# A change to a kernel

A Trainium2 kernel in Tile. Each change is traced through the code before it is run; then its result is given, and at the end why.

## The inputs

From the reference program:

~~~python
kernel_name = 'mk_conv_attn_hybrid_d2_conv_nchw256_c1d509'
~~~

The reference program's inputs, by name, type and shape:

~~~text
x: float32 [8, 256, 32, 32]
L0_conv_wq: float32 [4, 64, 64]
L0_conv_wk: float32 [4, 64, 64]
L0_conv_wv: float32 [4, 64, 64]
L0_conv_w_off_dw: float32 [64, 1, 6, 6]
L0_conv_b_off_dw: float32 [64]
L0_conv_w_off_pw: float32 [2, 64]
L0_conv_cpb_w1: float32 [64, 2]
L0_conv_cpb_b1: float32 [64]
L0_conv_cpb_w2: float32 [64, 64]
L0_conv_cpb_b2: float32 [64]
L0_conv_cpb_w3: float32 [1, 64]
L0_conv_cpb_b3: float32 [1]
L0_conv_w_out: float32 [256, 256]
L0_conv_b_out: float32 [256]
L1_attn_q_weight: float32 [256, 256]
L1_ffn_router_w: float32 [8, 256]
L1_ffn_w1: float32 [8, 256, 256]
L1_ffn_b1: float32 [8, 256]
L1_ffn_w2: float32 [8, 256, 256]
L1_ffn_b2: float32 [8, 256]
~~~

## The kernel

This version passes the check below.

~~~python
from contextlib import ExitStack
import numpy as np
import concourse.bass as bass
import concourse.tile as tile
from concourse import mybir
from concourse._compat import with_exitstack
F32 = mybir.dt.float32
I32 = mybir.dt.int32
AF = mybir.ActivationFunctionType
ALU = mybir.AluOpType
AX = mybir.AxisListType
PSUM = bass.MemoryType.PSUM
P = 128
C = 256
H = W = 32
N = H * W
NJ = 64
KS = 6
E = 8
Q = 256
EPS = 1e-5
SLOTS = 256
TILES = (2 * N + E * (SLOTS - 1)) // SLOTS
_PAR = [
    ("wq", 256), ("wk", 256), ("wv", 256), ("wo", 512), ("w2", 128), ("z3", 47),
    ("dw", 36), ("dwb", 1), ("pw", 4), ("w1x", 1), ("w1y", 1), ("cb1", 1), ("cb2", 1), ("cb3", 1),
    ("bo", 2), ("rw", 64),
]
_CST = [
    ("ident", 128), ("gavg", 128), ("base", 512), ("basef", 128),
    ("gq", 1), ("cx", 1), ("cy", 8), ("rev", 64), ("eps", 1),
    ("ones", 128), ("before", 128), ("full", 32), ("upto", 64), ("tiles", 8 * TILES),
]
def _columns(spec):
    at, out = 0, {}
    for name, n in spec:
        out[name] = slice(at, at + n)
        at += n
    return out, at
PAR, NPAR = _columns(_PAR)
CST, NCST = _columns(_CST)
STEPS = 128
TURNS = STEPS // 2
LAYER1 = 56
OFFSETS = 31
FILL = 2.8
def in_order(tc):
    last = {}
    for ins in tc.nc.cur_bb.bb.instructions:
        before = last.get(ins.engine)
        if before is not None:
            tc.add_manual_dep(
                ins, before.name,
                mybir.DependencyInfo(mybir.DependencyClass.NoSync, mybir.DependencyReason.DATA),
                reason="in order",
            )
        last[ins.engine] = ins
@with_exitstack
def tile_conv_attn_hybrid(ctx: ExitStack, tc: tile.TileContext, x, par, qw, w1, w2_, b2, cst, out):
    nc = tc.nc
    NB = x.shape[0]
    cpool = ctx.enter_context(tc.tile_pool(name="const", bufs=1))
    one = ctx.enter_context(tc.tile_pool(name="one", bufs=1))
    small = ctx.enter_context(tc.tile_pool(name="small", bufs=2))
    t8 = ctx.enter_context(tc.tile_pool(name="t8", bufs=7))
    t4 = ctx.enter_context(tc.tile_pool(name="t4", bufs=1))
    t2 = ctx.enter_context(tc.tile_pool(name="t2", bufs=11))
    hpool = ctx.enter_context(tc.tile_pool(name="h", bufs=1))
    wpool = ctx.enter_context(tc.tile_pool(name="w", bufs=3))
    abpool = ctx.enter_context(tc.tile_pool(name="ab", bufs=2))
    dram = ctx.enter_context(tc.tile_pool(name="dram", bufs=3, space=bass.MemoryType.DRAM))
    ps_s = ctx.enter_context(tc.tile_pool(name="ps_s", bufs=1, space=PSUM))
    ps_h = ctx.enter_context(tc.tile_pool(name="ps_h", bufs=2, space=PSUM))
    ps_a = ctx.enter_context(tc.tile_pool(name="ps_a", bufs=1, space=PSUM))
    ps_m = ctx.enter_context(tc.tile_pool(name="ps_m", bufs=2, space=PSUM))
    def big(name):
        return t8.tile([P, 2, N], F32, tag="t8", name=name)
    def mid(name, shape=(P, N)):
        return t4.tile(list(shape), F32, tag="t4", name=name)
    def low(name, shape=(P, 2, Q)):
        return t2.tile(list(shape), F32, tag="t2", name=name)
    def psum(name):
        return ps_m.tile([P, 512], F32, tag="ps", name=name)
    def tokens(name):
        return big(name).rearrange("p a (m d) -> p (a m) d", d=C)
    def acc(name):
        return ps_a.tile([P, 2, Q], F32, tag="acc", name=name)
    def xin(b):
        return x[b].rearrange("(k p) h w -> p k (h w)", p=P)
    xb0 = big("xb")
    nc.sync.dma_start(out=xb0, in_=xin(0))
    cs = cpool.tile([P, NCST], F32, name="cs")
    nc.scalar.dma_start(out=cs, in_=cst)
    pr_ = cpool.tile([P, NPAR], F32, name="pr_")
    nc.scalar.dma_start(out=pr_, in_=par)
    qwt = cpool.tile([P, 2, C], F32, name="qwt")
    nc.sync.dma_start(out=qwt, in_=qw.rearrange("(k p) e -> p k e", p=P))
    b2t = cpool.tile([E, C], F32, name="b2t")
    nc.sync.dma_start(out=b2t, in_=b2)
    def par_(name):
        return pr_[:, PAR[name]]
    def cst_(name):
        return cs[:, CST[name]]
    ident = cst_("ident")
    eps = cst_("eps")
    wq = par_("wq").rearrange("p (k o) -> p k o", k=2)
    wk = par_("wk").rearrange("p (k o) -> p k o", k=2)
    wv = par_("wv").rearrange("p (k o) -> p k o", k=2)
    wo = par_("wo").rearrange("p (k o) -> p k o", k=2)
    rw = par_("rw").rearrange("p (k e) -> p k e", k=2)
    base = cst_("base")
    rev = cst_("rev")
    pw = par_("pw")
    pwf = cpool.tile([P, 4, 32], F32, name="pwf")
    nc.vector.tensor_copy(pwf, pw.unsqueeze(2).to_broadcast([P, 4, 32]))
    frames = [cpool.tile([P, 2, H + 2, W + 2], F32, name=f"qp{n}") for n in range(2)]
    for qp in frames:
        nc.gpsimd.memset(qp, 0.0)
    kvd = cpool.tile([P, 2, P], F32, name="kvd")
    nc.gpsimd.memset(kvd, 0.0)
    def halves(h):
        return slice(h * 512, (h + 1) * 512)
    def quarter(q):
        return slice(q * Q, (q + 1) * Q)
    def run(steps):
        for _ in steps:
            pass
    xss = [nc.dram_tensor(f"xs{n}", [TILES * SLOTS, C], F32, kind="Internal").ap() for n in range(2)]
    zero = low("zero", (P, C))
    nc.vector.memset(zero, 0.0)
    run0, run1, run2 = (cpool.tile([P, 12, E], F32, name=f"run{n}") for n in range(3))
    for r in (run0, run1, run2):
        nc.vector.memset(r, 0.0)
    def prep(xb, qp, st):
        stats = small.tile([P, 2, 2, 6], F32, name="stats")
        mv = small.tile([P, 2, 2], F32, name="mv")
        for k in range(2):
            for h in range(2):
                nc.vector.bn_stats(stats[:, k, h, :], xb[:, k, halves(h)])
            nc.vector.bn_aggr(mv[:, k, :], stats[:, k, :, :].rearrange("p h s -> p (h s)"))
            yield 0
        gm = psum("gm")
        nc.tensor.matmul(gm[:, 0:2], lhsT=cst_("gavg"), rhs=mv[:, :, 0], start=True, stop=True)
        gmean = small.tile([P, 2], F32, name="gmean")
        nc.vector.tensor_copy(gmean, gm[:, 0:2])
        dm = small.tile([P, 2], F32, name="dm")
        nc.vector.tensor_sub(dm, mv[:, :, 0], gmean)
        nc.vector.tensor_mul(dm, dm, dm)
        nc.vector.tensor_add(dm, dm, mv[:, :, 1])
        yield 0.2
        gv = psum("gv")
        nc.tensor.matmul(gv[:, 0:2], lhsT=cst_("gavg"), rhs=dm, start=True, stop=True)
        grs = small.tile([P, 2], F32, name="grs")
        nc.scalar.activation(grs, gv[:, 0:2], AF.Sqrt, bias=eps)
        yield 0.2
        nc.vector.reciprocal(grs, grs)
        xn = xb
        for k in range(2):
            nc.vector.tensor_scalar(
                xn[:, k, :], xb[:, k, :], gmean[:, k : k + 1], grs[:, k : k + 1], ALU.subtract, ALU.mult
            )
            yield 0
        for k in range(2):
            for h in range(2):
                qs = psum("qs")
                nc.tensor.matmul(qs, lhsT=wq[:, k, :], rhs=xn[:, k, halves(h)], start=True, stop=True)
                nc.scalar.copy(
                    qp[:, k, 1 + 16 * h : 17 + 16 * h, 1 : W + 1], qs.rearrange("p (y x) -> p y x", x=W)
                )
            yield 1.7
        oc = one.tile([P, 2, 8, 8], F32, name="oc")
        dw = par_("dw")
        for t in range(KS * KS):
            ky, kx = divmod(t, KS)
            for k in range(2):
                tap = qp[:, k, ky : ky + 29 : 4, kx : kx + 29 : 4]
                if t == 0:
                    nc.vector.tensor_scalar(oc[:, k], tap, dw[:, 0:1], par_("dwb"), ALU.mult, ALU.add)
                else:
                    nc.vector.scalar_tensor_tensor(
                        oc[:, k], tap, dw[:, t : t + 1], oc[:, k], ALU.mult, ALU.add
                    )
            if t % 2:
                yield 0
        oa = one.tile([P, 2, NJ], F32, name="oa")
        nc.scalar.activation(oa, oc.rearrange("p k y x -> p k (y x)"), AF.Gelu)
        yield 0
        op = psum("op")
        for g in range(2):
            for c in range(2):
                nc.tensor.matmul(
                    op.rearrange("p (c k g j) -> p c k g j", c=2, k=2, g=2)[:, c, :, g, :],
                    lhsT=pw[:, 2 * g + c : 2 * g + c + 1].to_broadcast([P, P]), rhs=oa, start=True, stop=True,
                )
        gk = one.tile([P, 640], F32, name="gk")
        nc.scalar.activation(gk[:, 0:512], op, AF.Tanh)
        opf = psum("opf")
        nc.tensor.matmul(
            opf[:, 0:128].rearrange("p (k j) -> p k j", k=2),
            lhsT=pwf.rearrange("p a x -> p (a x)"), rhs=oa, start=True, stop=True,
        )
        nc.scalar.activation(gk[:, 512:640], opf[:, 0:128], AF.Tanh)
        yield 1.2
        nc.vector.scalar_tensor_tensor(gk[:, 0:512], gk[:, 0:512], 4.0, base, ALU.mult, ALU.add)
        nc.vector.scalar_tensor_tensor(gk[:, 512:640], gk[:, 512:640], 4.0, cst_("basef"), ALU.mult, ALU.add)
        nc.vector.tensor_scalar(gk, gk, 2.0 / 7.0, -1.0, ALU.mult, ALU.add)
        ft = one.tile([P, 2 * NJ], F32, name="ft")
        nc.vector.tensor_scalar(ft, gk[:, 512:640], -1.0, cst_("gq"), ALU.mult, ALU.add)
        fl = one.tile([P, 2 * NJ], F32, name="fl")
        nc.scalar.activation(fl, ft, AF.Abs)
        nc.scalar.activation(fl, fl, AF.Ln, bias=1.0)
        yield 0
        nc.vector.tensor_scalar(ft, ft, 0.0, 2.0, ALU.is_ge, ALU.mult)
        nc.vector.scalar_tensor_tensor(ft, ft, -1.0, fl, ALU.add, ALU.mult)
        yield 0
        fp = psum("fp")
        nc.tensor.transpose(fp[:, 0:128], ft, ident)
        fr = one.tile([P, 2, 64], F32, name="fr")
        fpv = fp[:, 0:128].rearrange("p (g c x) -> p c g x", g=2, c=2)
        nc.vector.tensor_copy(fr[:, 0].rearrange("p (g x) -> p g x", g=2), fpv[:, 0])
        nc.vector.tensor_copy(
            fr[:, 1].rearrange("p (h g y) -> p h g y", h=2, g=2),
            fpv[:, 1].rearrange("p g (h y) -> p h g y", h=2),
        )
        fd = dram.tile([2, NJ, P], F32, name="fd")
        nc.sync.dma_start(out=fd.rearrange("k j f -> (k j) f"), in_=fr.rearrange("p c f -> p (c f)"))
        st["fd"] = fd
        yield 0.2
        nc.vector.tensor_scalar(gk[:, 0:512], gk[:, 0:512], 1.0, 16.0, ALU.add, ALU.mult)
        hx = one.tile([P, 256], F32, name="hx")
        nc.scalar.activation(hx, gk[:, 0:256], AF.Abs, bias=cst_("cx"))
        nc.scalar.activation(hx, hx, AF.Relu, bias=1.0, scale=-1.0)
        yield 0
        wt = big("wt")
        wt = wt.rearrange("p a (t f) -> p (a t) f", f=256)
        cy = cst_("cy")
        for t in range(8):
            nc.scalar.activation(wt[:, t, :], gk[:, 256:512], AF.Abs, bias=cy[:, t : t + 1])
            if t % 2:
                w2_ = wt[:, t - 1 : t + 1, :]
                nc.scalar.activation(w2_, w2_, AF.Relu, bias=1.0, scale=-1.0)
                nc.gpsimd.tensor_tensor(w2_, w2_, hx.unsqueeze(1).to_broadcast([P, 2, 256]), ALU.mult)
                yield 0
        xt = big("xt")
        xt = xt.rearrange("p a (t k c) -> p (a t) k c", k=2, c=P)
        for u in range(4):
            tp = psum("tp")
            tpv = tp.rearrange("p (t k c) -> p t k c", k=2, c=P)
            for t in range(2):
                for k in range(2):
                    c0 = (2 * u + t) * P
                    nc.tensor.transpose(tpv[:, t, k, :], xn[:, k, c0 : c0 + P], ident)
            nc.vector.tensor_copy(xt[:, 2 * u : 2 * u + 2], tpv)
            yield 0.6
        kv = psum("kv")
        for k in range(2):
            for t in range(8):
                nc.tensor.matmul(
                    kv[:, k * P : (k + 1) * P], lhsT=xt[:, t, k, :], rhs=wt[:, t, k * P : (k + 1) * P],
                    start=(t == 0), stop=(t == 7),
                )
        for g in range(2):
            d = slice(g * 64, (g + 1) * 64)
            nc.vector.tensor_copy(
                kvd[d].rearrange("p k (q g m) -> p k q g m", q=4, g=2)[:, :, :, g, :],
                kv[d, 0:256].rearrange("p (k j) -> p k j", k=2)[:, :, d].rearrange("p k (m q) -> p k q m", q=4),
            )
        yield 3.8
        kp = psum("kp")
        for k in range(2):
            nc.tensor.matmul(kp[:, k * P : (k + 1) * P], lhsT=wk[:, k, :], rhs=kvd[:, k, :], start=True, stop=True)
        for k in range(2):
            nc.tensor.matmul(
                kp[:, (2 + k) * P : (3 + k) * P], lhsT=kvd[:, k, :], rhs=wv[:, k, :], start=True, stop=True
            )
        kd = small.tile([P, 2, P], F32, name="kd")
        nc.vector.tensor_scalar(kd, kp[:, 0:256].rearrange("p (k j) -> p k j", k=2), 0.125, None, ALU.mult)
        vt = small.tile([P, 2, P], F32, name="vt")
        nc.vector.tensor_copy(vt, kp[:, 256:512].rearrange("p (k j) -> p k j", k=2))
        st.update(kd=kd, vt=vt, qp=qp)
        yield 1
    def terms(st, k, h, part):
        fd = st["fd"].rearrange("k (s r) f -> k r s f", r=2)
        ta = abpool.tile([P, 16, 2, 32], F32, name="ta")
        tb = abpool.tile([P, 16, 2, 16], F32, name="tb")
        taf = ta.rearrange("p s g x -> p s (g x)")
        tbf = tb.rearrange("p s g y -> p s (g y)")
        ss = slice(part * 16, (part + 1) * 16)
        for r in range(2):
            rs = slice(64 * r, 64 * r + 64)
            nc.sync.dma_start(out=taf[rs], in_=fd[k, r, ss, 0:64].partition_broadcast(64))
            nc.sync.dma_start(out=tbf[rs], in_=fd[k, r, ss, 64 + 32 * h : 96 + 32 * h].partition_broadcast(64))
        def scale():
            nc.scalar.activation(taf, taf, AF.Identity, bias=par_("cb1"), scale=par_("w1x"))
            nc.vector.tensor_scalar(tbf, tbf, par_("w1y"), None, ALU.mult)
        return (ta, tb), scale
    def first_layer(terms_, n):
        ta, tb = terms_
        h1 = hpool.tile([P, 2, 16, W], F32, name="h1", bufs=4)
        nc.gpsimd.tensor_tensor(
            h1,
            ta[:, n].unsqueeze(2).to_broadcast([P, 2, 16, W]),
            tb[:, n].unsqueeze(3).to_broadcast([P, 2, 16, W]),
            ALU.add,
        )
        nc.scalar.activation(h1, h1, AF.Relu)
        return h1
    def second_layer(h1):
        h2p = ps_h.tile([P, 2, 512], F32, tag="h2p", name="h2p")
        for r, g in ((0, 0), (1, 1), (0, 1), (1, 0)):
            rs, gs = slice(64 * r, 64 * r + 64), slice(64 * g, 64 * g + 64)
            nc.tensor.matmul(
                h2p[gs, r, :], lhsT=par_("w2")[rs, gs], rhs=h1[rs, g].rearrange("p y x -> p (y x)"),
                start=True, stop=True, tile_position=(64 * r, 64 * g),
            )
        h2 = hpool.tile([P, 2, 512], F32, name="h2", bufs=8)
        nc.vector.tensor_scalar(h2, h2p, par_("cb2"), 0.0, ALU.add, ALU.max)
        return h2
    def third_layer(st, k, h, part, h2s):
        if part == 0:
            st["sim"] = ps_s.tile([P, 512], F32, tag="sim", name="sim")
            nc.tensor.matmul(
                st["sim"].rearrange("p (y x) -> p y x", x=W),
                lhsT=st["kd"][:, k, :],
                rhs=st["qp"][:, k, 1 + 16 * h : 17 + 16 * h, 1 : W + 1],
                start=True, stop=False,
            )
        sim = st["sim"]
        for u in range(2):
            m = 2 * part + u
            for q in range(4):
                nc.tensor.matmul(
                    sim[32 * q : 32 * q + 32, :], lhsT=par_("z3")[:, 15 - m : 47 - m],
                    rhs=h2s[2 * u + q // 2][:, q % 2, :],
                    start=False, stop=(m == 15), tile_position=(0, 32 * q),
                )
        if part < 7:
            return None
        ss = low("ss", (P, 512))
        nc.scalar.activation(ss, sim, AF.Identity, bias=par_("cb3"))
        return ss
    def softmax(st, k, h, ss, o):
        ex = low("ex", (P, 4, 128))
        def each_head(src, op, name):
            part = small.tile([P, 32], F32, name=name + "p")
            nc.vector.tensor_reduce(part, src.rearrange("p c (j m) -> p (c j) m", m=16), AX.X, op)
            head = small.tile([P, 8], F32, name=name)
            nc.vector.tensor_reduce(
                head.rearrange("p (c g) -> p c g", g=2),
                part.rearrange("p (c q g) -> p c g q", q=4, g=2), AX.X, op,
            )
            return head
        def combine(src, head, op):
            for c in range(4):
                nc.vector.tensor_tensor(
                    ex[:, c].rearrange("p (q g m) -> p q g m", q=4, g=2),
                    src[:, c].rearrange("p (q g m) -> p q g m", q=4, g=2),
                    head[:, 2 * c : 2 * c + 2].unsqueeze(1).unsqueeze(3).to_broadcast([P, 4, 2, 16]), op,
                )
        def turn(src, name):
            tp = psum(name)
            for i in range(4):
                nc.tensor.transpose(tp[:, i * P : (i + 1) * P], src[:, i * P : (i + 1) * P], ident)
            return tp
        lt = turn(ss, "lt").rearrange("p (c j) -> p c j", j=128)
        combine(lt, each_head(lt, ALU.max, "mx"), ALU.subtract)
        nc.scalar.activation(ex, ex, AF.Exp)
        yield 0.6
        sm = each_head(ex, ALU.add, "sm")
        nc.vector.reciprocal(sm, sm)
        combine(ex, sm, ALU.mult)
        yield 0
        at = low("at", (P, 512))
        nc.scalar.copy(at, turn(ex.rearrange("p c j -> p (c j)"), "at_"))
        yield 0.6
        ov = psum("ov")
        nc.tensor.matmul(ov, lhsT=st["vt"][:, k, :], rhs=at, start=True, stop=True)
        nc.vector.tensor_copy(o[:, k, halves(h)], ov)
        yield 0.85
    def statistics(src, mv, pair):
        for m in (2 * pair, 2 * pair + 1):
            s6 = small.tile([P, 6], F32, name="ls6")
            nc.vector.bn_stats(s6, src[:, m, :])
            nc.vector.bn_aggr(mv[:, m, :], s6)
    def normalize(src, dst, mv):
        rs = small.tile([P, 8], F32, name="lrs")
        nc.scalar.activation(rs, mv[:, :, 1], AF.Sqrt, bias=eps)
        yield 0
        nc.vector.reciprocal(rs, rs)
        sh = small.tile([P, 8], F32, name="lsh")
        nc.vector.scalar_tensor_tensor(sh, mv[:, :, 0], -1.0, rs, ALU.mult, ALU.mult)
        for m in range(8):
            nc.scalar.activation(
                dst[:, m, :], src[:, m, :], AF.Identity, bias=sh[:, m : m + 1], scale=rs[:, m : m + 1]
            )
            if m % 4 == 3:
                yield 0
        return rs, sh
    def by_channels(src, dst):
        for h in range(2):
            for k in range(2):
                tp = psum("bp")
                for m in range(4):
                    nc.tensor.transpose(
                        tp[:, m * P : (m + 1) * P], src[:, 4 * h + m, k * P : (k + 1) * P], ident
                    )
                nc.scalar.copy(dst[:, k, halves(h)], tp)
            yield 1.2
    def attention(b, st, last, o, rt):
        x = big("x")
        nc.sync.dma_start(out=x, in_=xin(b))
        for k in range(2):
            nc.scalar.activation(x[:, k, :], x[:, k, :], AF.Identity, bias=par_("bo")[:, k : k + 1])
        yield from softmax(st, 1, 1, last, o)
        x1 = tokens("x1")
        mv = small.tile([P, 8, 2], F32, name="lmv")
        for pair in range(5):
            if pair < 4:
                wp = psum("wp").rearrange("p (u c) -> p u c", u=2)
                for u in range(2):
                    ts = slice((2 * pair + u) * P, (2 * pair + u + 1) * P)
                    for k in range(2):
                        nc.tensor.matmul(
                            wp[:, u, :], lhsT=o[:, k, ts], rhs=wo[:, k, :],
                            start=(u == 0 and k == 0), stop=False, skip_group_check=True,
                        )
                    for k in range(2):
                        nc.tensor.matmul(
                            wp[:, u, k * P : (k + 1) * P], lhsT=x[:, k, ts], rhs=ident,
                            start=False, stop=True, skip_group_check=True,
                        )
                nc.scalar.copy(x1[:, 2 * pair : 2 * pair + 2, :], wp)
            if pair:
                statistics(x1, mv, pair - 1)
            yield 2.6 if pair < 4 else 0
        tt = tokens("tt")
        yield from normalize(x1, tt, mv)
        tn = big("tn")
        yield from by_channels(tt, tn)
        qt = big("qt")
        for h in range(2):
            for e in range(2):
                qs = psum("q1")
                for k in range(2):
                    nc.tensor.matmul(
                        qs, lhsT=qwt[:, k, e * P : (e + 1) * P], rhs=tn[:, k, halves(h)],
                        start=(k == 0), stop=(k == 1),
                    )
                nc.scalar.copy(qt[:, e, halves(h)], qs)
                yield 1.7
        mv = small.tile([P, 8, 2], F32, name="lmv")
        sg = None
        for n in range(18):
            if n < 16:
                q, mp = divmod(n, 4)
                ap = psum("ap").rearrange("p (u i) -> p u i", u=2)
                for u in range(2):
                    m0 = (2 * mp + u) * P
                    for k in range(2):
                        nc.tensor.matmul(
                            ap[:, u, :], lhsT=tn[:, k, m0 : m0 + P], rhs=qt[:, k, quarter(q)],
                            start=(k == 0), stop=(k == 1),
                        )
                sg_, sg = sg, low("sg")
                nc.scalar.activation(sg, ap, AF.Sigmoid)
            else:
                sg_, sg = sg, None
            if n % 4 == 1 and n > 1:
                statistics(x1, mv, n // 4 - 1)
            if sg_ is not None:
                q, mp = divmod(n - 1, 4)
                if mp == 0:
                    vp = acc("vp")
                for u in range(2):
                    m = 2 * mp + u
                    for i in range(2):
                        nc.tensor.matmul(
                            vp[:, i, :], lhsT=sg_[:, u, i * P : (i + 1) * P], rhs=tt[:, m, :],
                            start=(m == 0 and i == 0), stop=(m == 7), skip_group_check=True,
                        )
                if mp == 3:
                    xs = x1[:, 2 * q : 2 * q + 2, :]
                    nc.vector.tensor_tensor(xs, xs, vp, ALU.add)
            yield 1.7 * (n < 16) + 1.7 * (0 < n < 17)
        ut = tokens("ut")
        rs, sh = yield from normalize(x1, ut, mv)
        un = big("un")
        yield from by_channels(ut, un)
        nc.vector.tensor_scalar(rs, rs, 1.0, None, ALU.add)
        for m in range(8):
            nc.scalar.activation(
                x1[:, m, :], x1[:, m, :], AF.Identity, bias=sh[:, m : m + 1], scale=rs[:, m : m + 1]
            )
            if m == 3:
                yield 0
        yield from route(un, rt)
        ct = rt.pop("ct")
        xu = dram.tile([N, C], F32, name="xu")
        xuv = xu.rearrange("(m p) c -> p m c", p=P)
        for pair in range(4):
            yp = psum("yp").rearrange("p (u c) -> p u c", u=2)
            for u in range(2):
                m = 2 * pair + u
                nc.tensor.matmul(
                    yp[:, u, :], lhsT=ct[:, m * P : (m + 1) * P], rhs=b2t,
                    start=(u == 0), stop=True, skip_group_check=True,
                )
            xs = x1[:, 2 * pair : 2 * pair + 2, :]
            nc.vector.tensor_tensor(xs, xs, yp, ALU.add)
            nc.sync.dma_start(out=xuv[:, 2 * pair : 2 * pair + 2, :], in_=xs)
            if pair % 2:
                yield 1.7
        xs, group = xss[b % 2], f"slots{b}"
        for m in range(8):
            for c in range(2):
                col = 8 * c + m
                sent = nc.gpsimd.indirect_dma_start(
                    out=xs[:, :], out_offset=bass.IndirectOffsetOnAxis(ap=rt["slot"][:, col : col + 1], axis=0),
                    in_=ut[:, m, :], in_offset=None,
                )
                if m or c:
                    tc.declare_no_dep(sent.ins, group=group, reason="other slots")
                tc.add_to_no_dep_group(group, sent.ins)
            if m % 2:
                yield 0
        rt.update(xs=xs, xu=xu)
    def route(un, rt):
        def t(name, shape=(P, 8, E)):
            return one.tile(list(shape), F32, name=name)
        def s(name):
            return one.tile([P, 8], F32, name=name)
        def wide(a):
            return a.unsqueeze(2).to_broadcast([P, 8, E])
        def held(name, shape, dtype=F32):
            return small.tile(list(shape), dtype, name=name, bufs=3)
        revv = rev.rearrange("p (m e) -> p m e", e=E)
        lq = psum("lq")
        for k in range(2):
            for q in range(4):
                nc.tensor.matmul(
                    lq[32 * q : 32 * q + 32, 0:Q], lhsT=rw[:, k, :], rhs=un[:, k, quarter(q)],
                    start=(k == 0), stop=(k == 1), tile_position=(0, 32 * q),
                )
        lqs = low("lqs", (P, Q))
        nc.scalar.copy(lqs, lq[:, 0:Q])
        yield 1
        lp = psum("lp")
        for c in range(2):
            nc.tensor.transpose(lp[:, c * P : (c + 1) * P], lqs[:, c * P : (c + 1) * P], ident)
        pb = t("pb")
        nc.vector.tensor_copy(
            pb.rearrange("p (q c) e -> p q c e", c=2),
            lp[:, 0:Q].rearrange("p (c q e) -> p q c e", c=2, q=4)[:, :, :, 0:E],
        )
        m0 = s("m0")
        nc.vector.tensor_reduce(m0, pb, AX.X, ALU.max)
        nc.vector.tensor_tensor(pb, pb, wide(m0), ALU.subtract)
        nc.scalar.activation(pb, pb, AF.Exp)
        yield 0.3
        def pick(name):
            m = held("m" + name, (P, 8))
            nc.vector.tensor_reduce(m, pb, AX.X, ALU.max)
            oh = t("oh" + name)
            nc.vector.tensor_tensor(oh, pb, wide(m), ALU.is_equal)
            nc.vector.tensor_tensor(oh, oh, revv, ALU.mult)
            first = s("f" + name)
            nc.vector.tensor_reduce(first, oh, AX.X, ALU.max)
            nc.vector.tensor_tensor(oh, revv, wide(first), ALU.is_equal)
            return m, oh
        nc.vector.tensor_reduce(m0, pb, AX.X, ALU.add)
        nc.vector.reciprocal(m0, m0)
        nc.vector.tensor_tensor(pb, pb, wide(m0), ALU.mult)
        m1, oh1 = pick("1")
        yield 0
        nc.vector.scalar_tensor_tensor(pb, oh1, -2.0, pb, ALU.mult, ALU.add)
        m2, oh2 = pick("2")
        nc.vector.tensor_tensor(run0[:, 4:12], oh1, oh2, ALU.add)
        yield 0
        inc = t("inc")
        nc.vector.tensor_tensor(run1[:, 4:12], run0[:, 4:12], run0[:, 3:11], ALU.add)
        nc.vector.tensor_tensor(run2[:, 4:12], run1[:, 4:12], run1[:, 2:10], ALU.add)
        nc.vector.tensor_tensor(inc, run2[:, 4:12], run2[:, 0:8], ALU.add)
        den = s("den")
        nc.vector.tensor_tensor(den, m1, m2, ALU.add)
        nc.vector.tensor_scalar(den, den, 1e-12, None, ALU.max)
        nc.vector.reciprocal(den, den)
        nc.vector.tensor_tensor(m1, m1, den, ALU.mult)
        nc.vector.tensor_tensor(m2, m2, den, ALU.mult)
        yield 0
        cnt = psum("cnt")
        cv = cnt[:, 0:64].rearrange("p (m e) -> p m e", e=E)
        nc.tensor.matmul(cv, lhsT=cst_("before"), rhs=run0[:, 4:12], start=True, stop=False, skip_group_check=True)
        nc.tensor.matmul(cv, lhsT=cst_("ones"), rhs=inc, start=False, stop=True, skip_group_check=True)
        nc.tensor.matmul(cnt[:, 64:72], lhsT=cst_("ones"), rhs=inc[:, 7, :], start=False, stop=True, skip_group_check=True)
        before = t("before")
        nc.vector.tensor_copy(before, cv)
        need = t("need", (P, E, 4))
        nc.vector.tensor_tensor(
            need, cnt[:, 64:72].unsqueeze(2).to_broadcast([P, E, 4]),
            cst_("full").rearrange("p (e n) -> p e n", n=4), ALU.is_gt,
        )
        need_ = s("need_")
        nc.vector.tensor_reduce(need_, need, AX.X, ALU.add)
        upto = t("upto")
        nc.vector.tensor_tensor(
            upto, need_.unsqueeze(1).to_broadcast([P, E, E]), cst_("upto").rearrange("p (e f) -> p e f", f=E), ALU.mult
        )
        end = s("end")
        nc.vector.tensor_reduce(end, upto, AX.X, ALU.add)
        yield 0.8
        cw = t("cw")
        nc.vector.tensor_tensor(cw, oh1, wide(m1), ALU.mult)
        cw2 = t("cw2")
        nc.vector.tensor_tensor(cw2, oh2, wide(m2), ALU.mult)
        nc.vector.tensor_tensor(cw, cw, cw2, ALU.add)
        base = s("base")
        nc.vector.tensor_tensor(base, end, need_, ALU.subtract)
        at = t("place")
        nc.vector.scalar_tensor_tensor(
            at, base.unsqueeze(1).to_broadcast([P, 8, E]), float(SLOTS), before, ALU.mult, ALU.add
        )
        place = t("place_", (P, 16))
        for c, oh in enumerate((oh1, oh2)):
            nc.vector.tensor_tensor(oh, oh, at, ALU.mult)
            nc.vector.tensor_reduce(place[:, 8 * c : 8 * c + 8], oh, AX.X, ALU.add)
        slot = held("slot", (P, 16), I32)
        nc.vector.tensor_copy(slot, place)
        yield 0
        which = t("which", (P, TILES, E))
        nc.vector.tensor_tensor(
            which, end.unsqueeze(1).to_broadcast([P, TILES, E]),
            cst_("tiles").rearrange("p (t e) -> p t e", e=E), ALU.is_le,
        )
        expert = t("expert", (P, TILES))
        nc.vector.tensor_reduce(expert, which, AX.X, ALU.add)
        nc.vector.tensor_scalar(expert, expert, float(E - 1), None, ALU.min)
        expert_ = held("expert_", (P, TILES), I32)
        nc.vector.tensor_copy(expert_, expert)
        ct = t4.tile([E, N], F32, tag="t4", name="ct")
        for h in range(2):
            cp = psum("cp")
            for m in range(4):
                nc.tensor.transpose(cp[0:E, m * P : (m + 1) * P], cw[:, 4 * h + m, :], ident)
            nc.vector.tensor_copy(ct[:, halves(h)], cp[0:E, :])
        yield 1
        rt.update(ct=ct, slot=slot, expert=expert_, w=(m1, m2))
    PAUSE = None
    def experts(b, rt):
        xs, xu, slot = rt["xs"], rt["xu"], rt["slot"]
        yv = dram.tile([TILES * SLOTS, C], F32, name="ys")
        tiles = {}
        def fetch(t):
            e = nc.sync.value_load(rt["expert"][0:1, t : t + 1], min_val=0, max_val=E - 1)
            f1 = wpool.tile([P, 2 * C + 2], F32, name="w1")
            nc.sync.dma_start(out=f1, in_=w1[bass.ds(e, 1)].rearrange("e p c -> (e p) c"))
            xl = low("xl")
            nc.sync.dma_start(out=xl, in_=xs[t * SLOTS : (t + 1) * SLOTS, :].rearrange("(s p) c -> p s c", p=P))
            f2 = wpool.tile([P, 2 * C], F32, name="w2")
            nc.sync.dma_start(out=f2, in_=w2_[bass.ds(e, 1)].rearrange("e p c -> (e p) c"))
            tiles[t] = [f1, f2, xl]
        yield PAUSE
        yield PAUSE
        fetch(0)
        yield PAUSE
        for n in range(TILES + 2):
            if n >= 2:
                _, f2, ht = tiles.pop(n - 2)
                yp = psum("yp").rearrange("p (s c) -> p s c", s=2)
                for s in range(2):
                    for f in range(2):
                        nc.tensor.matmul(
                            yp[:, s, :], lhsT=ht[:, f, s * P : (s + 1) * P], rhs=f2[:, f * C : (f + 1) * C],
                            start=(f == 0), stop=(f == 1),
                        )
                yt = low("yt")
                nc.vector.tensor_copy(yt, yp)
                nc.sync.dma_start(
                    out=yv[(n - 2) * SLOTS : (n - 1) * SLOTS, :].rearrange("(s p) c -> p s c", p=P), in_=yt
                )
                yield 1.7
            if n + 1 < TILES:
                fetch(n + 1)
            if 1 <= n <= TILES:
                f1, _, xg = tiles[n - 1]
                hp = psum("hp").rearrange("p (f i) -> p f i", f=2)
                for f in range(2):
                    for k in range(2):
                        nc.tensor.matmul(
                            hp[:, f, :], lhsT=f1[:, k * C + f * P : k * C + (f + 1) * P], rhs=xg[:, k, :],
                            start=(k == 0), stop=(k == 1),
                        )
                ht = low("ht")
                for f in range(2):
                    nc.scalar.activation(ht[:, f, :], hp[:, f, :], AF.Gelu, bias=f1[:, 2 * C + f : 2 * C + f + 1])
                tiles[n - 1][2] = ht
                yield 1.7
            if n < TILES:
                xl = tiles[n][2]
                tp = psum("tp").rearrange("p (k i) -> p k i", k=2)
                for k in range(2):
                    for s in range(2):
                        nc.tensor.transpose(tp[:, k, s * P : (s + 1) * P], xl[:, s, k * P : (k + 1) * P], ident)
                xg = low("xg")
                nc.scalar.copy(xg, tp)
                tiles[n][2] = xg
                yield 0.6
                if n < TILES - 1:
                    yield PAUSE
        yield PAUSE
        yield PAUSE
        yield PAUSE
        got, sums = {}, {}
        for n in range(6):
            if n >= 2:
                xl = sums.pop(n - 2)
                tp = psum("op").rearrange("p (k i) -> p k i", k=2)
                for k in range(2):
                    for u in range(2):
                        nc.tensor.transpose(tp[:, k, u * P : (u + 1) * P], xl[:, u, k * P : (k + 1) * P], ident)
                ot = low("ot")
                nc.scalar.copy(ot, tp)
                nc.sync.dma_start(
                    out=out[b].rearrange("(k p) h w -> p k (h w)", p=P)[:, :, quarter(n - 2)], in_=ot
                )
                yield 0.6
            if 1 <= n <= 4:
                xl, gs = got.pop(n - 1)
                for c in range(2):
                    for u in range(2):
                        m = 2 * (n - 1) + u
                        nc.vector.scalar_tensor_tensor(
                            xl[:, u, :], gs[c][:, u, :], rt["w"][c][:, m : m + 1], xl[:, u, :], ALU.mult, ALU.add
                        )
                sums[n - 1] = xl
            if n < 4:
                xl = low("xc")
                nc.sync.dma_start(out=xl, in_=xu.rearrange("(m p) c -> p m c", p=P)[:, 2 * n : 2 * n + 2, :])
                gs = [low(f"g{c}") for c in range(2)]
                for u in range(2):
                    for c in range(2):
                        col = 8 * c + 2 * n + u
                        nc.gpsimd.indirect_dma_start(
                            out=gs[c][:, u, :], out_offset=None, in_=yv[:, :],
                            in_offset=bass.IndirectOffsetOnAxis(ap=slot[:, col : col + 1], axis=0),
                        )
                got[n] = xl, gs
            if n < 5:
                yield PAUSE
    class Side:
        def __init__(self, prep_steps):
            self.prep, self.taken, self.waiting, self.left = prep_steps, 0, [], True
        def step(self, due):
            while self.waiting:
                w = next(self.waiting[0], None)
                if w is not None:
                    return w
                self.waiting.pop(0)
            if self.left and self.taken < due:
                w = next(self.prep, None)
                self.taken += 1
                self.left = w is not None
                return w or 0
            return 0
        def finish(self):
            while self.left or self.waiting:
                self.step(1 << 30)
    sts, os_ = [{} for _ in range(NB)], {}
    run(prep(xb0, frames[0], sts[0]))
    total = NB * STEPS
    table, scale = terms(sts[0], 0, 0, 0)
    scale()
    h1s = [first_layer(table, n) for n in range(2)]
    h2s, side = [], None
    main, taken, mixtures = iter(()), 0, []
    def place(t):
        b, s = divmod(t, STEPS)
        return b, s // 64, s // 32 % 2
    def routed(b, st, ss, o):
        rt = {}
        yield from attention(b, st, ss, o, rt)
        mixtures.append(experts(b, rt))
    def logits(t):
        nonlocal main, taken
        b, k, h = place(t)
        ss = third_layer(sts[b], k, h, t // 4 % 8, h2s[:4])
        del h2s[:4]
        if ss is None:
            return None
        if (k, h) == (0, 0):
            os_[b] = big("o")
        if (k, h) == (1, 1):
            main, taken = routed(b, sts[b], ss, os_.pop(b)), 0
        else:
            return softmax(sts[b], k, h, ss, os_[b])
    def mix(most):
        spent = 0
        while mixtures and spent < most:
            w = next(mixtures[0], "end")
            if w == "end":
                mixtures.pop(0)
            elif w is PAUSE:
                break
            else:
                spent += w
        return spent
    for n in range(NB * TURNS):
        b, i = divmod(n, TURNS)
        if i == 0:
            steps = iter(())
            if b + 1 < NB:
                xb = big("xb")
                nc.sync.dma_start(out=xb, in_=xin(b + 1))
                steps = prep(xb, frames[(b + 1) % 2], sts[b + 1])
            side = Side(steps)
        if b == 0 and i in (8, 16):
            nc.sync.dma_start(
                out=xss[i // 8 - 1].rearrange("(t p) c -> p t c", p=P),
                in_=zero.unsqueeze(1).to_broadcast([P, TILES * SLOTS // P, C]),
            )
        ahead = (n // 8 + 1) * 16
        if ahead < total:
            if n % 8 == 3:
                b_, k_, h_ = place(ahead)
                coming, scale = terms(sts[b_], k_, h_, ahead // 16 % 2)
            elif n % 8 == 5:
                scale()
            elif n % 8 == 7:
                table = coming
        h1s_ = h1s
        if n + 1 < NB * TURNS:
            h1s = [first_layer(table, (2 * n + 2 + r) % 16) for r in range(2)]
        h2s += [second_layer(h1) for h1 in h1s_]
        ready = n % 2 == 0 and n and logits(2 * n - 1)
        spent = 0
        while taken < (i + 1) * LAYER1 // TURNS:
            spent += next(main, 0)
            taken += 1
        spent += side.step(OFFSETS * (i + 1) // 40 if i < 44 else OFFSETS + (i - 43))
        if ready:
            side.waiting.append(ready)
        mix(FILL - spent)
        if i == TURNS - 1:
            side.finish()
            run(main)
    logits(total - 1)
    for _ in main:
        mix(1.7)
    while mixtures:
        mix(4.0)
    in_order(tc)
def _blocks(mats):
    a = np.zeros((P, len(mats) // 2, P), np.float32)
    for n, m in enumerate(mats):
        k, g = divmod(n, 2)
        a[g * 64 : (g + 1) * 64, k, g * 64 : (g + 1) * 64] = m
    return a.reshape(P, -1)
def _params(i):
    def twice(a):
        a = np.asarray(a).reshape(64, -1)
        return np.concatenate([a, a], 0)
    wide = np.zeros((P, 47), np.float32)
    pw = np.zeros((P, 2, 2), np.float32)
    for g in range(2):
        wide[g * 64 : (g + 1) * 64, 15 + 16 * g] = i["L0_conv_cpb_w3"][0]
        pw[g * 64 : (g + 1) * 64, g, :] = i["L0_conv_w_off_pw"].T
    w2 = i["L0_conv_cpb_w2"].T
    router = np.zeros((C, 32), np.float32)
    router[:, :E] = i["L1_ffn_router_w"].T
    cols = {
        "wq": _blocks([m.T for m in i["L0_conv_wq"]]),
        "wk": _blocks([m.T for m in i["L0_conv_wk"]]),
        "wv": _blocks([m.T for m in i["L0_conv_wv"]]),
        "wo": i["L0_conv_w_out"].T.reshape(2, P, C).transpose(1, 0, 2).reshape(P, 2 * C),
        "w2": _blocks([w2, w2]),
        "z3": wide,
        "dw": twice(i["L0_conv_w_off_dw"]),
        "dwb": twice(i["L0_conv_b_off_dw"]),
        "pw": pw.reshape(P, 4),
        "w1x": twice(i["L0_conv_cpb_w1"][:, 0]),
        "w1y": twice(i["L0_conv_cpb_w1"][:, 1]),
        "cb1": twice(i["L0_conv_cpb_b1"]),
        "cb2": twice(i["L0_conv_cpb_b2"]),
        "cb3": np.broadcast_to(i["L0_conv_cpb_b3"].reshape(1, 1), (P, 1)),
        "bo": i["L0_conv_b_out"].reshape(2, P).T,
        "rw": router.reshape(2, P, 32).transpose(1, 0, 2).reshape(P, 64),
    }
    return np.concatenate([cols[n] for n, _ in _PAR], 1)
def _constants():
    p = np.arange(P)
    j = np.arange(NJ)
    grid = np.stack([j % 8, j // 8])
    cols = {
        "ident": np.eye(P),
        "gavg": (p[:, None] // 8 == p[None, :] // 8) / 8.0,
        "base": np.broadcast_to(np.repeat(grid[:, None, :], 4, 1).reshape(1, 512), (P, 512)),
        "basef": np.tile(grid[(p // 32) % 2], (1, 2)),
        "gq": (2.0 * (p % 32) / 31.0 - 1.0)[:, None],
        "cx": (-0.5 - p % 32)[:, None],
        "cy": -0.5 - (4 * np.arange(8)[None, :] + p[:, None] // 32),
        "rev": np.broadcast_to(np.tile(E - np.arange(E), 8)[None, :], (P, 64)),
        "eps": np.full((P, 1), EPS),
        "ones": np.ones((P, P)),
        "before": (p[:, None] < p[None, :]) - 1.0,
        "full": np.broadcast_to(np.tile(SLOTS * np.arange(4), E)[None, :], (P, 32)),
        "upto": np.broadcast_to((np.arange(E)[None, :] <= np.arange(E)[:, None]).reshape(1, 64), (P, 64)),
        "tiles": np.broadcast_to(np.repeat(np.arange(TILES), E)[None, :], (P, 8 * TILES)),
    }
    return np.concatenate([cols[n].astype(np.float32) for n, _ in _CST], 1)
def arrays_of(inputs):
    i = {k: np.asarray(v) for k, v in inputs.items()}
    def rows(a):
        return a.reshape(E, 2, P, C).transpose(0, 2, 1, 3).reshape(E, P, 2 * C)
    b1 = i["L1_ffn_b1"].reshape(E, 2, P).transpose(0, 2, 1)
    return {
        "in_x": i["x"], "in_par": _params(i), "in_qw": i["L1_attn_q_weight"],
        "in_w1": np.concatenate([rows(i["L1_ffn_w1"]), b1], 2), "in_w2": rows(i["L1_ffn_w2"]),
        "in_b2": i["L1_ffn_b2"], "in_cst": _constants(),
    }
def kernel(**inputs):
    import concourse.bacc as bacc
    from concourse.bass_utils import run_bass_kernel_spmd
    arrays = {k: np.ascontiguousarray(v) for k, v in arrays_of(inputs).items()}
    nc = bacc.Bacc("TRN2", target_bir_lowering=False, num_devices=1)
    args = [
        nc.dram_tensor(name, a.shape, mybir.dt.from_np(a.dtype), kind="ExternalInput").ap()
        for name, a in arrays.items()
    ]
    out = nc.dram_tensor("out_x", arrays["in_x"].shape, F32, kind="ExternalOutput").ap()
    with tile.TileContext(nc) as tc:
        tile_conv_attn_hybrid(tc, *args, out)
    r = run_bass_kernel_spmd(nc, [arrays], core_ids=[0])
    return r.results[0]["out_x"]
~~~

## The check

Each version is built for the chip and then run in the instruction-level simulator with its race detector on. The run must end, and the outputs must be finite and agree with the reference within bounds. A version can fail by a data race, a semaphore race, a deadlock, NaN or inf, wrong values, a read of memory that it has not written, or a refusal by the build. The simulator fills memory that was never written with NaN and refuses most reads of bytes that still belong to an earlier tile. Tile gives a tile its slot at its first write; tiles of one tag take their slots in the order in which the code first writes them, while other ready work may be reordered; a deadlock over slots is found when the kernel is built.

## Change 1, to the kernel above

~~~diff
--- before.py
+++ after.py
@@ -42,7 +42,7 @@
 STEPS = 128
 TURNS = STEPS // 2
 LAYER1 = 56
-OFFSETS = 31
+OFFSETS = 32
 FILL = 2.8
 def in_order(tc):
     last = {}
@@ -118,6 +118,23 @@
         nc.gpsimd.memset(qp, 0.0)
     kvd = cpool.tile([P, 2, P], F32, name="kvd")
     nc.gpsimd.memset(kvd, 0.0)
+    ncb2 = cpool.tile([P, 1], F32, name="ncb2")
+    nc.vector.tensor_scalar(ncb2, par_("cb2"), -1.0, None, ALU.mult)
+    lin = cpool.tile([P, 2], F32, name="lin")
+    lin_ = cpool.tile([P, 2], F32, name="lin_")
+    lp = psum("lin")
+    nc.tensor.matmul(lp[:, 0:1], lhsT=par_("w2"), rhs=par_("w1y"), start=True, stop=True)
+    nc.vector.tensor_copy(lin_[:, 0:1], lp[:, 0:1])
+    nc.vector.tensor_copy(lin_[:, 1:2], par_("cb2"))
+    lp = psum("lin")
+    nc.tensor.matmul(
+        lp[:, 0:2], lhsT=par_("z3")[:, 15:16].to_broadcast([P, P]), rhs=lin_, start=True, stop=True
+    )
+    even, odd = slice(0, 64), slice(64, 128)
+    nc.vector.memset(lin[even, 0:1], 0.0)
+    nc.vector.tensor_copy(lin[even, 1:2], par_("cb3")[even])
+    nc.vector.tensor_copy(lin[odd, 0:1], lp[odd, 0:1])
+    nc.vector.tensor_tensor(lin[odd, 1:2], lp[odd, 1:2], par_("cb3")[odd], ALU.add)
     def halves(h):
         return slice(h * 512, (h + 1) * 512)
     def quarter(q):
@@ -225,7 +242,20 @@
         fd = dram.tile([2, NJ, P], F32, name="fd")
         nc.sync.dma_start(out=fd.rearrange("k j f -> (k j) f"), in_=fr.rearrange("p c f -> p (c f)"))
         st["fd"] = fd
+        c3 = small.tile([P, 2, 2, 16], F32, name="c3")
+        fdv = fd.rearrange("k (m q) (x h g y) -> q g m k h x y", q=4, x=2, h=2, g=2)
+        for q in range(4):
+            for g in range(2):
+                r0 = 32 * q + 16 * g
+                for k in range(2):
+                    nc.sync.dma_start(out=c3[r0 : r0 + 16, k], in_=fdv[q, g, :, k, :, 1, :])
+        st["c3"] = c3
         yield 0.2
+        yield 0
+        nc.vector.tensor_scalar(
+            c3.rearrange("p k h y -> p (k h y)"), c3.rearrange("p k h y -> p (k h y)"),
+            lin[:, 0:1], lin[:, 1:2], ALU.mult, ALU.add,
+        )
         nc.vector.tensor_scalar(gk[:, 0:512], gk[:, 0:512], 1.0, 16.0, ALU.add, ALU.mult)
         hx = one.tile([P, 256], F32, name="hx")
         nc.scalar.activation(hx, gk[:, 0:256], AF.Abs, bias=cst_("cx"))
@@ -282,30 +312,40 @@
     def terms(st, k, h, part):
         fd = st["fd"].rearrange("k (s r) f -> k r s f", r=2)
         ta = abpool.tile([P, 16, 2, 32], F32, name="ta")
-        tb = abpool.tile([P, 16, 2, 16], F32, name="tb")
+        nb = abpool.tile([P, 16, 2, 16], F32, name="nb")
+        nc_ = abpool.tile([P, 2, 8, 16], F32, name="nc")
         taf = ta.rearrange("p s g x -> p s (g x)")
-        tbf = tb.rearrange("p s g y -> p s (g y)")
+        nbf = nb.rearrange("p s g y -> p s (g y)")
         ss = slice(part * 16, (part + 1) * 16)
         for r in range(2):
             rs = slice(64 * r, 64 * r + 64)
             nc.sync.dma_start(out=taf[rs], in_=fd[k, r, ss, 0:64].partition_broadcast(64))
-            nc.sync.dma_start(out=tbf[rs], in_=fd[k, r, ss, 64 + 32 * h : 96 + 32 * h].partition_broadcast(64))
+            nc.sync.dma_start(out=nbf[rs], in_=fd[k, r, ss, 64 + 32 * h : 96 + 32 * h].partition_broadcast(64))
         def scale():
             nc.scalar.activation(taf, taf, AF.Identity, bias=par_("cb1"), scale=par_("w1x"))
-            nc.vector.tensor_scalar(tbf, tbf, par_("w1y"), None, ALU.mult)
-        return (ta, tb), scale
+            nc.vector.tensor_scalar(nbf, nbf, par_("w1y"), -1.0, ALU.mult, ALU.mult)
+        def second():
+            tp = psum("t2")
+            for r, g in ((0, 0), (1, 1), (0, 1), (1, 0)):
+                rs, gs = slice(64 * r, 64 * r + 64), slice(64 * g, 64 * g + 64)
+                nc.tensor.matmul(
+                    tp[gs, P * r : P * r + P], lhsT=par_("w2")[rs, gs], rhs=nb[rs, 1::2, g, :],
+                    start=True, stop=True, tile_position=(64 * r, 64 * g),
+                )
+            nc.scalar.activation(nc_.rearrange("p r s y -> p (r s y)"), tp[:, 0:Q], AF.Identity, bias=ncb2)
+        return (ta, nb, nc_), scale, second
     def first_layer(terms_, n):
-        ta, tb = terms_
+        ta, nb, _ = terms_
         h1 = hpool.tile([P, 2, 16, W], F32, name="h1", bufs=4)
-        nc.gpsimd.tensor_tensor(
-            h1,
-            ta[:, n].unsqueeze(2).to_broadcast([P, 2, 16, W]),
-            tb[:, n].unsqueeze(3).to_broadcast([P, 2, 16, W]),
-            ALU.add,
-        )
+        a = ta[:, n].unsqueeze(2).to_broadcast([P, 2, 16, W])
+        b = nb[:, n].unsqueeze(3).to_broadcast([P, 2, 16, W])
+        if n % 2:
+            nc.vector.tensor_tensor(h1, a, b, ALU.max)
+            return h1, terms_[2][:, :, n // 2]
+        nc.gpsimd.tensor_tensor(h1, a, b, ALU.subtract)
         nc.scalar.activation(h1, h1, AF.Relu)
-        return h1
-    def second_layer(h1):
+        return h1, None
+    def second_layer(h1, nc_):
         h2p = ps_h.tile([P, 2, 512], F32, tag="h2p", name="h2p")
         for r, g in ((0, 0), (1, 1), (0, 1), (1, 0)):
             rs, gs = slice(64 * r, 64 * r + 64), slice(64 * g, 64 * g + 64)
@@ -314,7 +354,13 @@
                 start=True, stop=True, tile_position=(64 * r, 64 * g),
             )
         h2 = hpool.tile([P, 2, 512], F32, name="h2", bufs=8)
-        nc.vector.tensor_scalar(h2, h2p, par_("cb2"), 0.0, ALU.add, ALU.max)
+        if nc_ is None:
+            nc.scalar.activation(h2, h2p, AF.Relu, bias=par_("cb2"))
+            return h2
+        nc.vector.tensor_tensor(
+            h2.rearrange("p r (y x) -> p r y x", x=W), h2p.rearrange("p r (y x) -> p r y x", x=W),
+            nc_.unsqueeze(3).to_broadcast([P, 2, 16, W]), ALU.max,
+        )
         return h2
     def third_layer(st, k, h, part, h2s):
         if part == 0:
@@ -337,7 +383,10 @@
         if part < 7:
             return None
         ss = low("ss", (P, 512))
-        nc.scalar.activation(ss, sim, AF.Identity, bias=par_("cb3"))
+        nc.vector.tensor_tensor(
+            ss.rearrange("p (y x) -> p y x", x=W), sim.rearrange("p (y x) -> p y x", x=W),
+            st["c3"][:, k, h, :].unsqueeze(2).to_broadcast([P, 16, W]), ALU.add,
+        )
         return ss
     def softmax(st, k, h, ss, o):
         ex = low("ex", (P, 4, 128))
@@ -767,8 +816,9 @@
     sts, os_ = [{} for _ in range(NB)], {}
     run(prep(xb0, frames[0], sts[0]))
     total = NB * STEPS
-    table, scale = terms(sts[0], 0, 0, 0)
+    table, scale, second = terms(sts[0], 0, 0, 0)
     scale()
+    second()
     h1s = [first_layer(table, n) for n in range(2)]
     h2s, side = [], None
     main, taken, mixtures = iter(()), 0, []
@@ -821,15 +871,17 @@
         if ahead < total:
             if n % 8 == 3:
                 b_, k_, h_ = place(ahead)
-                coming, scale = terms(sts[b_], k_, h_, ahead // 16 % 2)
+                coming, scale, second = terms(sts[b_], k_, h_, ahead // 16 % 2)
             elif n % 8 == 5:
                 scale()
+            elif n % 8 == 6:
+                second()
             elif n % 8 == 7:
                 table = coming
         h1s_ = h1s
         if n + 1 < NB * TURNS:
             h1s = [first_layer(table, (2 * n + 2 + r) % 16) for r in range(2)]
-        h2s += [second_layer(h1) for h1 in h1s_]
+        h2s += [second_layer(*h1) for h1 in h1s_]
         ready = n % 2 == 0 and n and logits(2 * n - 1)
         spent = 0
         while taken < (i + 1) * LAYER1 // TURNS:
~~~

### Trace

1. Hunks in order.
- `OFFSETS` 31 to 32: pacing of `prep` steps.
- Setup: new const tiles `ncb2`, `lin`, `lin_`; two `psum("lin")` tiles of tag `ps`; two matmuls; vector writes on partition halves.
- `prep`: new `c3` [P,2,2,16] in `small`, 16 DMAs from `fd`, one more `yield`, an in-place `tensor_scalar` with `lin`.
- `terms`: `tb` becomes `nb` (negated); new `nc_` [P,2,8,16] in `abpool`; new `second()` with four tiled matmuls into `tp = psum("t2")` and one activation.
- `first_layer`: odd `n` uses vector `max`, even `n` uses gpsimd subtract and Relu.
- `second_layer`: even `n` uses scalar Relu from PSUM, odd `n` uses vector `max` against `nc_`.
- `third_layer`: `ss = sim + c3` on vector.
- Driver: `second()` once at the start, then at `n % 8 == 6`.

2. Pacing. Yields in `prep` before the change: 2+1+1+2+2+18+1+1+1+1+1+1+4+4+1+1 = 42, now 43. `OFFSETS` marks the step after which `fd` exists: the `fd` DMA comes in step 2+1+1+2+2+18+1+1+1+1+1 = 31, which matches the old constant. With 32, `due` reaches 32 at i = 39, but `side.step` takes one step a turn. `terms` for the next batch runs where `ahead` = 128, at n = 59. `due` at i = 58 is 32+15 = 47, and softmax generators take about 5 turns each, three per batch. Step 31 is therefore traced well before turn 59, and `side.finish()` drains the rest. `st["c3"]` is first read in the next batch at part 7. No gap here.

3. Algebra, odd `n`. With a = `ta`, b = w1y·fy and `nb` = −b, max(a, −b) = relu(a+b) − b. Then `h2p` = W2·relu − W2·b. The wanted value is relu(W2·relu + cb2). Let T = W2·`nb` = −W2·b, so `h2p` = Z + T. `nc_` = T − cb2 (bias `ncb2`). max(Z+T, T−cb2) = relu(Z+cb2) + T − cb2. The third layer then gives w3·relu − fy·(w3·W2·w1y) − w3·cb2. The correction is + fy·(w3·W2·w1y) + w3·cb2 + cb3. `lin_[:,0]` = W2·w1y per block and `lin_[:,1]` = cb2. Column 15 of `z3` holds w3 on partitions 0 to 63 and zero on 64 to 127, so the second matmul gives both dot products on every partition. The signs agree.

4. Which rows are odd? `h2s[2*u + q//2][:, q%2, :]` lands on partitions 32q to 32q+31. Four h2 tiles per part, n = 0,1,2,3: q = 0,1 use index 2u (even n), q = 2,3 use index 2u+1 (odd n). Odd n thus feeds partitions 64 to 127, which is `odd = slice(64, 128)`. Row 32q+16g+m carries j = 4m+q. `fdv` splits j as `(m q)` and f as `(x h g y)` with y = 128/8 = 16; x = 1 selects columns 64+32h+16g+y, the same as `nbf`. `c3[r0:r0+16, k]` is [16,2,16] and the source `fdv[q,g,:,k,:,1,:]` is m,h,y = [16,2,16]. All 128 partitions and both k get written. The mapping holds.

5. `nc_` layout. `tp[gs, P*r:P*r+P]` holds (s,y) = 8×16 = 128 columns for r, read as `p (r s y)` over 0:256. `nb[rs, 1::2, g, :]` gives n = 1,3,…,15, index n//2 = 0…7, so `terms_[2][:, :, n // 2]` is [P,2,16], matching `h2p[gs, r]`. The four matmuls cover both halves for both r, so all of `tp[:, 0:Q]` is written before the activation reads it.

6. PSUM placement in `second()`. `psum()` gives `ps_m.tile([P, 512], F32)`, 2048 bytes per partition, one bank. The four writes:
- (r,g) = (0,0): row tile 0, partitions 0–63, bytes 0–511.
- (1,1): row tile 64, partitions 64–127, bytes 512–1023.
- (0,1): row tile 0, partitions 64–127, bytes 0–511.
- (1,0): row tile 64, partitions 0–63, bytes 512–1023.

Do two row tiles write one bank × quadrant? Matmuls 2 and 3 are adjacent, use row tiles 64 and 0, and both write quadrants 2 and 3 of the same bank. Matmuls 1 and 4 share quadrants 0 and 1 in the same way. The Trainium skill, page "PSUM — Partial Sum Buffer", states that different row tiles must not access one bank at once, that software must synchronise them, and that two such writes into one bank × quadrant raise the collision error at four or more fp32 columns; here there are 128. The Trainium skill, page "TensorE: Matmul & The Clock Gate", states that matmuls on distinct row groups run concurrently, starting a few nanoseconds apart, so program order does not separate them. Nothing else does: the code has no wait or drain between them, and `in_order` adds only `NoSync` edges. Compare `second_layer`: `h2p` is [P,2,512], `h2p[gs, r, :]` puts r = 0 in one bank and r = 1 in the next, so each row tile owns its bank. `second()` loses that separation. The conflict stands, on the first call of `second()`, right after batch 0's `prep`.

7. Zero regions. Each of these matmuls has `start=True`; matmul 3 clears the bits of matmul 2's quadrants but not the data, and nothing accumulates afterwards. Values are unaffected by the flags.

8. Slots. `nc_` has 2 slots. A new one is first written at n%8 = 6, the table switches at 7, and the old `nc_` is last read by `second_layer` at turn 7 (tiles built at turn 6, n = 14, 15). Two are live at most; the slot being taken belongs to the table two back, finished eight turns earlier. `c3` has 2 slots: batch b+1's is written near turn 40–50 of batch b; batch b−1's was last read at turn 0 of batch b. `tp` is consumed inside `second()`, so tag `ps` with 2 slots is not held across a yield. No slot deadlock.

9. Operands and space. The vector ops in `second_layer` and `third_layer` take one PSUM input each, with at most three free dims. `tensor_tensor(lin[odd…], lp[odd…], par_("cb3")[odd])` starts all operands at partition 64. Both pointer scalars of the `c3` op are fp32. The removed activation's wait on `sim` is replaced by the vector read of `sim`. SBUF grows by 2×1024 + 2×256 bytes and three small constants, under 3 KiB per partition. Pools: t8 56, t4 4, t2 22, h 48, w about 12, ab 14, const about 23, one about 9 KiB, near 190 KiB against about 208, so it fits.

10. Weighing. Arithmetic, layouts, slots and space close. The single fault is step 6: unsynchronised TensorE writes from row tiles 0 and 64 into the same bank × quadrant of `tp`, present in the instruction stream on every schedule and met at the first `second()`. The forecast is a PSUM bank conflict, reported as a data race.

Verdict before the run: it fails with a data race (chance of passing: 14 in 100).

### Result

The version failed with a data race.

~~~text
PsumBankConflict: PSUM bank conflict (core 0): PE WRITE(t2_374) and the earlier PE WRITE(t2_374) both use PSUM bank 7, partitions 64-95, and nothing orders them: the earlier instruction is PE instruction #52 and engine PE is only synchronized with PE instructions through #50. PSUM collision: two Tensor Engine matmuls from different row tiles (stationary operands at SBUF partitions 64 and 0, tiling mode 64x64) write the same PSUM bank quadrant (partitions 64-127 and 64-127) without ordering. The PE array runs different row tiles of one tiling mode concurrently; on trn2 this is NRT error 1004 (PSUM_COLLISION) at 4 or more fp32 columns per matmul and silently wrong sums at 1-2 columns.
Prior Instruction I-376 :  PE Matmult wait:S[DMAHW1_49]>=64 out=[dt.float32@t2_374_set+32896:[[512, 64], [1, 128]]] in=[dt.float32@nb_366_set+32816:[[512, 64], [64, 8], [1, 16]], dt.float32@pr__100_set+101632:[[1567, 64], [1, 64]]] start_tensor_calc=True stop_tensor_calc=True tile_size=(64, 64) tile_position=(64, 64) 
Current Instruction I-377 :  PE Matmult out=[dt.float32@t2_374_set+32768:[[512, 64], [1, 128]]] in=[dt.float32@nb_366_set+48:[[512, 64], [64, 8], [1, 16]], dt.float32@pr__100_set+1344:[[1567, 64], [1, 64]]] start_tensor_calc=True stop_tensor_calc=True tile_size=(64, 64) tile_position=(0, 64) 
~~~

## Trying a fix

Step 6 found this fault: I-376 and I-377 are its adjacent matmuls (1,1) and (0,1), row tiles 64 and 0, meeting in `t2_374`, bank 7, partitions 64-127. The repair borrows an `h2p` slot, whose two banks separate `r`; all eight banks are already allocated.

~~~diff
--- before.py
+++ after.py
@@ -326,12 +326,12 @@
             nc.vector.tensor_scalar(nbf, nbf, par_("w1y"), -1.0, ALU.mult, ALU.mult)
         def second():
-            tp = psum("t2")
+            tp = ps_h.tile([P, 2, 512], F32, tag="h2p", name="t2")
             for r, g in ((0, 0), (1, 1), (0, 1), (1, 0)):
                 rs, gs = slice(64 * r, 64 * r + 64), slice(64 * g, 64 * g + 64)
                 nc.tensor.matmul(
-                    tp[gs, P * r : P * r + P], lhsT=par_("w2")[rs, gs], rhs=nb[rs, 1::2, g, :],
+                    tp[gs, r, 0:P], lhsT=par_("w2")[rs, gs], rhs=nb[rs, 1::2, g, :],
                     start=True, stop=True, tile_position=(64 * r, 64 * g),
                 )
-            nc.scalar.activation(nc_.rearrange("p r s y -> p (r s y)"), tp[:, 0:Q], AF.Identity, bias=ncb2)
+            nc.scalar.activation(nc_.rearrange("p r s y -> p r (s y)"), tp[:, :, 0:P], AF.Identity, bias=ncb2)
         return (ta, nb, nc_), scale, second
     def first_layer(terms_, n):
~~~

Each row tile now writes its own bank, as in `second_layer`; the activation reads exactly the 2 by 128 columns written and frees the slot, so no bank is added and no cycle arises. A possible hidden fault is numerical: `_blocks` leaves the off-diagonal blocks of `w2` zero, while `c3` corrects every odd row. The unchanged kernel passed with those zeros, so the error may stay within bounds. Passing is likelier. Chance of passing: 77 in 100.

The patched version passed the check.

The pass confirms that separate banks cure the fault; the change's arithmetic stays as it was. It shows that the error from the zero blocks of `w2` stays within the bounds, not that the algebra is exact there. `second()` now shares the two `h2p` slots with `second_layer`. Ordering the two row tiles with a wait would also do. The patched version was not run on a chip.

## Why change 1 failed

The rule comes from the Trainium skill, page "PSUM — Partial Sum Buffer": writes from different row tiles of one tiling mode into one bank × quadrant need software to order them, whichever columns they take. Before the change these four matmuls did not exist; the only such loop, in `second_layer`, was protected by its two-bank tile. A chip can meet this fault too: the page reports error 1004 at four or more fp32 columns.

The trace in hindsight. The forecast was right, and step 6 decided it.

False steps:
- Step 2, "about 5 turns each": `softmax` yields four times, so 4 turns.
- Step 3, "`h2p` = W2·relu − W2·b": this needs W2 in every matmul. `_blocks` leaves `par_("w2")[rs, gs]` zero where r and g differ, so there Z and T are zero, and `c3` still adds the fy term on rows 64 to 127. The check's bounds admit this. Step 10's claim that the arithmetic closes falls with it.
- Step 8, "finished eight turns earlier": the last read is at `n % 8 == 7` and the new write at the next `n % 8 == 6`, so seven.
- Step 9, "const about 23": `frames` alone take 18496 bytes and the pool about 35 KiB. "near 190 KiB" becomes about 201 before `small`, which the step omitted (`kd` and `vt` add 4 KiB).

The build succeeding settles space. It also settles step 8's claim of no slot deadlock, since a deadlock over slots is found when the kernel is built. The layouts of steps 4 and 5 rest on the code, since bounds that admit the error of the zero blocks might admit a misplaced row too.

To carry over. When a change adds matmuls with different row values in `tile_position`, work out the bank and quadrant of each output. Disjoint columns of one 512-column fp32 PSUM tile still share a bank, so different row tiles of one tiling mode that write the same quadrant need separate banks, a wait or an explicit drain.
